# A change to a kernel

A Trainium2 kernel in Tile. Each change is traced through the code before it is run; then its result is given, and at the end why.

## The inputs

From the reference program:

~~~python
kernel_name = 'mk_metaformer_d2_conv_nchw128_67af74'
~~~

The reference program's inputs, by name, type and shape:

~~~text
x: float32 [4, 128, 128, 128]
L0_conv_w_off: float32 [18, 128, 3, 3]
L0_conv_w_conv: float32 [128, 128, 3, 3]
L0_ffn_router_w: float32 [128, 8]
L0_ffn_router_b: float32 [8]
L0_ffn_expert_w: float32 [8, 128, 128]
L0_ffn_expert_b: float32 [8, 128]
L1_conv_alphas: float32 [128, 128]
L1_conv_betas: float32 [128, 128]
L1_ffn_gate_w: float32 [64, 128]
L1_ffn_gate_b: float32 [64]
L1_ffn_weight1: float32 [64, 129, 512]
L1_ffn_weight2: float32 [64, 513, 128]
~~~

## The kernel

This version passes the check below. Parts that the changes do not touch are left out, as marked.

~~~python
from contextlib import ExitStack
import concourse.bass as bass
import concourse.tile as tile
from concourse import mybir
from concourse.masks import make_identity
from concourse._compat import with_exitstack
F32 = mybir.dt.float32
I32 = mybir.dt.int32
U32 = mybir.dt.uint32
AF = mybir.ActivationFunctionType
ALU = mybir.AluOpType
AX = mybir.AxisListType
PSUM = bass.MemoryType.PSUM
DRAM = bass.MemoryType.DRAM
P = 128
NB = 4
NTOK = P * P
E0 = 8
E1 = 64
RUNS = 64
HID = 512
NJ = HID // P
TOPK = 8
KEPT = TOPK // 2
EC = 4
NC = E1 // EC
LATE = NB - 1
TAPS = 9
EPS_C = 1e-6
EPS_T = 1e-5
RB = 8
CB = 16
TW = P + 1
TC = P + 2
OWN = 9
LEFT = (
# ... lines 37 to 42 left out
AHEAD = 7
BANKS = 6
BLOCK = 64
FILL = "fill"
DONE = "done"
class InOrder:
    def __init__(self, tc, engine):
        self.tc, self.engine = tc, engine
    def __getattr__(self, name):
        issue = getattr(self.engine, name)
        def issued(*args, **kwargs):
            return self.tc.keep_in_program_order(issue(*args, **kwargs))
        return issued
class Engines:
    def __init__(self, tc):
        nc = tc.nc
        self.tensor, self.vector = InOrder(tc, nc.tensor), InOrder(tc, nc.vector)
        self.scalar, self.gpsimd = InOrder(tc, nc.scalar), InOrder(tc, nc.gpsimd)
        self.sync = InOrder(tc, nc.sync)
class Turns:
    def __init__(self):
        self.slot = 0
        self.hop = 1
        self.routed = 0
        self.paused = False
        self.jobs = []
        self.filled = {}
    def start(self, job, wait=0, later=False):
        self.jobs.append([job, self.slot + wait, False, later])
    def resume(self, one):
        what = next(one[0], DONE)
        if what is DONE:
            self.jobs.remove(one)
            return False
        one[2] = what is FILL
        one[1] = self.slot + (0 if one[2] else what)
        return True
    def steps(self):
        for one in self.jobs[:]:
            while one[1] <= self.slot and not one[2]:
                if not self.resume(one):
                    break
    def fill(self):
        self.filled[self.slot] = self.filled.get(self.slot, 0) + 1
    def fills(self, spare):
        for one in sorted(self.jobs, key=lambda one: one[3]):
            while one[2]:
                taken = sum(self.filled.get(self.slot - i, 0) for i in range(self.hop))
                if taken + spare >= BANKS or self.filled.get(self.slot, 0) + 2 >= BANKS:
                    return
                self.fill()
                if not self.resume(one):
                    break
def row_groups():
    groups = []
    for g in range(31):
        y, z = 1 + 2 * g, 126 - 2 * g
        groups.append(([y, y + 1, z, z + 1], [3, 2, 1, 0], [(0, y, 2), (2, z, 2)]))
    groups.append(([63, 64, 65, 0], [2, 1, 0, 3], [(0, 63, 3), (3, 0, 1)]))
    return groups
def runs_of(runs, first, step):
    if len({n for _, _, n in runs}) > 1:
        return [(slice(s, s + n), first(y, n)) for s, y, n in runs]
    (_, y, n), (_, z, _) = runs
    ap = first(y, n)
    dims = list(ap.ap)
    return [
        (
            slice(0, 2 * n),
            bass.AP(ap.tensor, ap.offset, [dims[0], [(z - y) * step, 2]] + dims[1:]),
        )
    ]
# ... lines 115 to 131 left out
):
    nc = tc.nc
    out_cm = out.rearrange("b c h w -> b c (h w)")
    const = ctx.enter_context(tc.tile_pool(name="const", bufs=1))
    dram = ctx.enter_context(tc.tile_pool(name="dram", bufs=1, space=DRAM))
    ident = const.tile([P, P], F32, name="ident")
    make_identity(nc, ident)
    eps_c = const.tile([P, 1], F32, name="eps_c")
    nc.vector.memset(eps_c, EPS_C)
    eps_t = const.tile([P, 1], F32, name="eps_t")
    nc.vector.memset(eps_t, EPS_T)
    x2_d = [dram.tile([NTOK, P], F32, name=f"x2_d{b}") for b in range(NB)]
    def x2_cols(b):
        return x2_d[b].rearrange("(x y) c -> x (y c)", y=P)
    best = [const.tile([P, RUNS, TOPK], F32, name=f"best{i}") for i in range(2)]
    best_at = [const.tile([P, RUNS, TOPK], U32, name=f"best_at{i}") for i in range(2)]
    nmax = [const.tile([P, P // 4], F32, name=f"nmax{i}") for i in range(2)]
    esum = [const.tile([P, P // 4], F32, name=f"esum{i}") for i in range(2)]
    iota = const.tile([P, RUNS * TOPK], F32, name="iota")
    token = [const.tile([P, KEPT], F32, name=f"token{b}") for b in range(NB)]
    index = [const.tile([P, KEPT], I32, name=f"index{b}") for b in range(NB)]
    val = [const.tile([P, KEPT], F32, name=f"val{b}") for b in range(NB)]
    with ExitStack() as main:
        wts = main.enter_context(tc.tile_pool(name="wts", bufs=1))
        phase_a, sampling = (main.enter_context(ExitStack()) for _ in range(2))
        pa = phase_a.enter_context(tc.tile_pool(name="pa", bufs=2, side="right"))
        pt = phase_a.enter_context(tc.tile_pool(name="pt", bufs=1, side="right"))
        pb = main.enter_context(tc.tile_pool(name="pb", bufs=2))
        pw = sampling.enter_context(tc.tile_pool(name="pw", bufs=2))
        pg = sampling.enter_context(tc.tile_pool(name="pg", bufs=AHEAD))
        p_x = main.enter_context(tc.tile_pool(name="p_x", bufs=BANKS, space=PSUM))
        p_s = main.enter_context(tc.tile_pool(name="p_s", bufs=1, space=PSUM))
        tabs = main.enter_context(tc.tile_pool(name="tabs", bufs=2, space=DRAM))
        def bank(shape, name):
            return p_x.tile(shape, F32, name=name, tag="bank")
        eng = Engines(tc)
        turns = Turns()
        sums = p_s.tile([P, 4, P], F32, name="sums")
        spread = p_s.tile([P, 2, 4, 4 * TAPS], F32, name="spread")
        class Image:
            def __init__(self, b):
                self.b = b
                self.table = tabs.tile([TW * TC, 2 * P], F32, name=f"table{b}", tag="table")
                self.grid = self.table.rearrange("(i j) e -> i j e", j=TC)
                self.index = pw.tile([P, P, TAPS], I32, name=f"index{b}", tag="index")
                self.weight = {}
                self.xc = {}
                self.z = {}
                self.tails = {}
                self.read = self.normed = self.continued = self.sent = 0
                self.offsets = self.placed = 0
                self.left = 0
            def load(self, t):
                self.xc[t] = pa.tile([P, RB, P], F32, name="xc", tag="xc")
                eng.sync.dma_start(
                    out=self.xc[t], in_=x[self.b, :, t * RB : (t + 1) * RB, :]
                )
            def border(self):
                eng.sync.dma_start(
                    out=self.grid[0:P, 0 : TC : TC - 1, :],
                    in_=zeros.unsqueeze(1).to_broadcast([P, 2, 2 * P]),
                )
                eng.sync.dma_start(
                    out=self.grid[P:TW, 0 : TC : TC - 1, :],
                    in_=zeros[0:1].unsqueeze(1).to_broadcast([1, 2, 2 * P]),
                )
        first = Image(0)
        first.load(0)
        first.load(1)
        woff_sb = wts.tile([P, 3, 6 * TAPS], F32, name="woff_sb")
        nc.sync.dma_start(out=woff_sb, in_=w_off)
        wconv_sb = wts.tile([P, TAPS, P], F32, name="wconv_sb")
        nc.sync.dma_start(out=wconv_sb, in_=w_conv)
        rw_sb = wts.tile([P, E0], F32, name="rw_sb")
        nc.sync.dma_start(out=rw_sb, in_=router_w)
        rb_bc = wts.tile([P, E0], F32, name="rb_bc")
        nc.sync.dma_start(out=rb_bc, in_=router_b.unsqueeze(0).to_broadcast([P, E0]))
        ew_sb = wts.tile([P, E0, P], F32, name="ew_sb")
        nc.sync.dma_start(out=ew_sb, in_=expert_w.rearrange("e d c -> d e c"))
        eb_sb = wts.tile([4 * E0, 4, P], F32, name="eb_sb")
        nc.vector.memset(eb_sb, 0.0)
        for s in range(4):
            nc.sync.dma_start(out=eb_sb[s * E0 : (s + 1) * E0, s, :], in_=expert_b)
        zeros = wts.tile([P, 2 * P], F32, name="zeros")
        nc.vector.memset(zeros, 0.0)
        pads = [wts.tile([P, 4, P + 2], F32, name=f"pad{i}") for i in range(3)]
        for pad in pads:
            nc.vector.memset(pad, 0.0)
        aT_sb = wts.tile([P, P], F32, name="aT_sb")
        nc.sync.dma_start(out=aT_sb, in_=alphas)
        gwT_sb = wts.tile([P, 2 * E1], F32, name="gwT_sb")
        gb_sb = wts.tile([P, 1], F32, name="gb_sb")
        for h in range(2):
            nc.sync.dma_start(out=gwT_sb[:, h * E1 : (h + 1) * E1], in_=gate_w)
            nc.sync.dma_start(out=gb_sb[h * E1 : (h + 1) * E1], in_=gate_b.unsqueeze(1))
        flip = wts.tile([P, P], F32, name="flip")
        nc.gpsimd.memset(flip, 0.0)
# ... lines 229 to 238 left out
        iota_i = pb.tile([P, RUNS * TOPK], I32, name="iota_i", tag="junk", bufs=1)
        nc.gpsimd.iota(iota_i, pattern=[[1, RUNS * TOPK]], base=0, channel_multiplier=0)
        nc.vector.tensor_copy(iota, iota_i)
        by_i = wts.tile([P, CB, 3, 3], I32, name="by_i")
        nc.gpsimd.iota(by_i, pattern=[[1, CB], [1, 3], [0, 3]], base=0, channel_multiplier=0)
        by = wts.tile([P, CB, TAPS], F32, name="by")
        nc.vector.tensor_copy(by, by_i.rearrange("p y a b -> p y (a b)"))
        bx_i = wts.tile([P, 3, 3], I32, name="bx_i")
        nc.gpsimd.iota(bx_i, pattern=[[0, 3], [1, 3]], base=0, channel_multiplier=1)
        bx = wts.tile([P, TAPS], F32, name="bx")
        nc.vector.tensor_copy(bx, bx_i.rearrange("p a b -> p (a b)"))
        e_i = wts.tile([P, E0], I32, name="e_i")
        nc.gpsimd.iota(e_i, pattern=[[1, E0]], base=0, channel_multiplier=0)
        e_f = wts.tile([P, E0], F32, name="e_f")
        nc.vector.tensor_copy(e_f, e_i)
        def stats_tile(pool, n, tag):
            return pool.tile([P, n, 2], F32, name=f"{tag}_mv", tag=f"{tag}_mv")
        def stats(pool, src, mv, tag):
            st = pool.tile([P, 6], F32, name=f"{tag}_st", tag=f"{tag}_st")
            eng.vector.bn_stats(st, src)
            eng.vector.bn_aggr(mv, st)
        def scales(pool, mv, n, eps, tag):
            r = pool.tile([P, n], F32, name=f"{tag}_rs", tag=f"{tag}_rs")
            eng.scalar.activation(r, mv[:, :, 1], AF.Sqrt, bias=eps)
            yield 1
            eng.vector.reciprocal(r, r)
            nb = pool.tile([P, n], F32, name=f"{tag}_nb", tag=f"{tag}_nb")
            eng.vector.scalar_tensor_tensor(nb, mv[:, :, 0], -1.0, r, ALU.mult, ALU.mult)
            return r, nb
        def normalise(src, dst, n, rn):
            r, nb = rn
            for i in range(n):
                eng.scalar.activation(
                    dst(i), src(i), AF.Identity, bias=nb[:, i : i + 1], scale=r[:, i : i + 1]
                )
        def transposes(src, n, by=None):
            tr = bank([P, n, P], "tr")
            for i in range(n):
                if by is None:
                    eng.tensor.transpose(tr[:, i, :], src(i), ident)
                else:
                    eng.tensor.matmul(
                        tr[:, i, :], lhsT=src(i), rhs=by, is_transpose=True, start=True, stop=True
                    )
            return tr
        centre = wts.tile([P, P], F32, name="centre")
        eng.vector.tensor_scalar(centre, ident, -1.0 / P, None, ALU.add)
        for w in [rw_sb] + [ew_sb[:, 4 * h : 4 * h + 4, :] for h in range(2)]:
            pw_c = bank(list(w.shape), "centred")
            eng.tensor.matmul(pw_c, lhsT=centre, rhs=w, start=True, stop=True)
            eng.scalar.copy(w, pw_c)
        def block(im, t):
            while im.continued < t - 1 or im.sent < t - 1 or im.read < 2 * t:
                yield 1
            last = t == P // RB
            ent = pa.tile([P, RB + 1, P], F32, name=f"ent{im.b}_{t}", tag="ent")
            if t == 0:
# ... lines 296 to 298 left out
            else:
                if t == 0 and 0 not in im.xc:
                    im.load(0)
                xc = im.xc.pop(t)
                if (t + 1) * RB < P and t + 1 not in im.xc:
                    im.load(t + 1)
            im.tails[t] = ent[:, RB, :]
            halves = []
            def half(h):
                j = 2 * t + h
                yield FILL
                tr = transposes(lambda i: xc[:, 4 * h + i, :], 4)
                im.read += 1
                yield turns.hop
                raw = pa.tile([P, 4, P], F32, name="raw", tag="raw")
                eng.scalar.copy(raw, tr)
                yield 1
                mv = stats_tile(pa, 4, "a")
                for i in range(4):
                    stats(pa, raw[:, i, :], mv[:, i, :], "a")
                    if i == 1 and turns.hop > 1:
                        yield 1
                yield 1
                rn = yield from scales(pa, mv, 4, eps_c, "a")
                yield 1
                normalise(lambda i: raw[:, i, :], lambda i: ent[:, 1 + 4 * h + i, :], 4, rn)
                yield 1
                yield FILL
                tr = transposes(lambda i: ent[:, 1 + 4 * h + i, :], 4)
                halves.append(h)
                yield turns.hop
                pad = pads[j % 3]
                eng.scalar.copy(pad[:, :, 1 : P + 1], tr)
                yield 1
                yield FILL
                po = bank([6 * TAPS, 4, P], "po")
                for k in range(3):
                    eng.tensor.matmul(
                        po,
                        lhsT=woff_sb[:, k, :],
                        rhs=pad[:, :, k : k + P],
                        start=(k == 0),
                        stop=(k == 2),
                    )
                yield turns.hop
                os = pa.tile([6 * TAPS, 4, P], F32, name="os", tag="os")
                eng.scalar.copy(os, po)
                yield 1
                q, i0 = divmod(4 * j, CB)
                while im.offsets < j or im.placed < q - 1:
                    yield 1
                im.offsets = j + 1
                yield FILL
                tr = bank([P, 4, 6 * TAPS], "tr")
                for i in range(4):
                    eng.tensor.transpose(
                        tr[:, i, :], os[:, i, :], ident[0 : 6 * TAPS, 0 : 6 * TAPS]
                    )
                yield turns.hop
                if i0 == 0:
                    im.z[q] = pa.tile([P, CB + 2, 6 * TAPS], F32, name=f"z{im.b}_{q}", tag="z")
                    if q == 0:
                        eng.vector.memset(im.z[q][:, 0, :], 0.0)
                    else:
                        eng.scalar.copy(im.z[q - 1][:, CB + 1, :], tr[:, 0, :])
                eng.scalar.copy(im.z[q][:, 1 + i0 : 5 + i0, :], tr)
                if i0 == 0 and q > 0:
                    eng.scalar.copy(im.z[q][:, 0, :], im.z[q - 1][:, CB, :])
                    turns.start(positions(im, q - 1), 1)
                if 4 * j + 4 == P:
                    eng.vector.memset(im.z[q][:, CB + 1, :], 0.0)
                    turns.start(positions(im, q), 1)
            if not last:
                yield 1
                turns.start(half(0))
                yield turns.hop
                turns.start(half(1))
            while im.normed < t:
                yield 1
            if t > 0:
                eng.scalar.copy(ent[:, 0, :], im.tails.pop(t - 1))
                im.continued = t
            while not last and len(halves) < 2:
                yield 1
            im.normed = t + 1
            n = 1 if last else RB
            i0 = t * RB
            yield 1
            pairs = ent[:, 0:2, :].rearrange("p i c -> p (i c)").unsqueeze(1)
            pairs = bass.AP(
                pairs.tensor, pairs.offset, [pairs.ap[0], [P, n], [1, 2 * P]]
            )
            eng.sync.dma_start(
                out=im.grid[i0 : i0 + n, 1 : P + 1, :].rearrange("i x e -> x i e"), in_=pairs
            )
            im.sent = t + 1
            im.left -= 1
        def axis_of(pos, which):
            lo = pt.tile([P, CB, TAPS], F32, name=f"lo{which}", tag=f"lo{which}")
            li = pt.tile([P, CB, TAPS], I32, name=f"li{which}", tag="li")
            up = pt.tile([P, CB, TAPS], F32, name=f"up{which}", tag="up")
            w = pt.tile([P, 2, CB, TAPS], F32, name=f"w{which}", tag=f"w{which}")
# ... lines 401 to 407 left out
            yield 1
            eng.vector.tensor_tensor(w[:, 1], pos, lo, ALU.subtract)
            eng.vector.tensor_scalar(w[:, 0], w[:, 1], -1.0, 1.0, ALU.mult, ALU.add)
            yield 1
            return lo, w
        def positions(im, q):
            rows = slice(q * CB, (q + 1) * CB)
            z = im.z.pop(q).rearrange("p y (a o) -> p y a o", a=3)
            off = pt.tile([P, CB, 2 * TAPS], F32, name="off", tag="off")
            eng.vector.tensor_tensor(off, z[:, 0:CB, 0, :], z[:, 1 : CB + 1, 1, :], ALU.add)
            eng.vector.tensor_tensor(off, off, z[:, 2 : CB + 2, 2, :], ALU.add)
            im.placed = q + 1
            yield 1
            off = off.rearrange("p y (k d) -> p y k d", d=2)
            py = pt.tile([P, CB, TAPS], F32, name="py", tag="py")
            eng.vector.scalar_tensor_tensor(
                py, by, float(q * CB), off[:, :, :, 0], ALU.add, ALU.add
            )
            px = pt.tile([P, CB, TAPS], F32, name="px", tag="px")
            eng.vector.tensor_tensor(
                px, off[:, :, :, 1], bx.unsqueeze(1).to_broadcast([P, CB, TAPS]), ALU.add
            )
            yield 1
            ylo, wy = yield from axis_of(py, "y")
            xlo, wx = yield from axis_of(px, "x")
            eng.vector.scalar_tensor_tensor(xlo, ylo, float(TC), xlo, ALU.mult, ALU.add)
            eng.vector.tensor_copy(im.index[:, rows, :], xlo)
            im.weight[q] = pw.tile(
                [P, CB, TAPS, 4], F32, name=f"weight{im.b}_{q}", tag="weight", bufs=3 * P // CB // 2
            )
            for s in range(4):
                if s % 2 == 0:
                    yield 1
                eng.vector.tensor_tensor(
                    im.weight[q][:, :, :, s], wy[:, s % 2], wx[:, s // 2], ALU.mult
                )
            im.left -= 1
        def table_of(im, pitch):
            base = turns.slot
            im.left = P // RB + 1 + P // CB
            for t in range(P // RB + 1):
                while turns.slot < base + int(t * pitch):
                    yield 1
                turns.start(block(im, t))
        class Group:
            def __init__(self, im, number, rows, minus, runs):
                self.im, self.b, self.number = im, im.b, number
                self.rows, self.minus, self.runs = rows, minus, runs
            def begin(self):
                self.xg = pb.tile([P, 4, P], F32, name="xg", tag="xg")
                for s, rows in runs_of(
                    self.runs,
                    lambda y, n: x[self.b, :, y : y + n, :].rearrange("c y x -> c (y x)"),
                    P,
                ):
                    eng.sync.dma_start(
                        out=self.xg[:, s, :].rearrange("p s x -> p (s x)"), in_=rows
                    )
            def weights(self, parity):
                self.w = spread[:, parity]
                for s, y, n in self.runs:
                    while n:
                        c = min(n, CB - y % CB)
                        w = self.im.weight[y // CB][:, y % CB : y % CB + c]
                        eng.scalar.copy(
                            self.w[:, s : s + c], w.rearrange("p y k s -> p y (k s)")
                        )
                        s, y, n = s + c, y + c, n - c
            def convolved(self, k0, sT):
                yield 1
                if k0 == 0:
                    eng.tensor.matmul(sums, lhsT=ident, rhs=self.xg, start=True, stop=False)
                for i in range(3):
                    eng.tensor.matmul(
                        sums,
                        lhsT=wconv_sb[:, k0 + i, :],
                        rhs=sT[:, i],
                        start=False,
                        stop=(k0 + i + 1 == TAPS),
                    )
                    if i < 2:
                        yield 1
                if k0 + 3 == TAPS:
                    yield turns.hop
                    yield from mixed(self)
        class Row:
            def __init__(self, group, s):
                self.group, self.s = group, s
                self.y = group.rows[s]
        class Chunk:
            def __init__(self, row, k0):
                self.row, self.k0 = row, k0
                self.shared = k0 > 0
            def gather(self):
                self.g = pg.tile([P, 3, 4, P], F32, name="g", tag="g")
                for i in range(3):
                    k = self.k0 + i
                    eng.gpsimd.indirect_dma_start(
                        out=self.g[:, i].rearrange("p s c -> p (s c)"),
                        out_offset=None,
                        in_=self.row.group.im.table,
                        in_offset=bass.IndirectOffsetOnAxis(
                            ap=self.row.group.im.index[:, self.row.y, k : k + 1], axis=0
                        ),
                    )
            def weighted(self):
                n = 2 if self.shared else 3
                gf = self.g[:, 0:n].rearrange("p k s c -> p (k s) c")
                w = self.row.group.w[:, self.row.s, 4 * self.k0 : 4 * (self.k0 + n)]
                eng.vector.tensor_tensor(
                    gf, gf, w.unsqueeze(2).to_broadcast(list(gf.shape)), ALU.mult
                )
            def weighted_too(self):
                g, y = self.g[:, 2], self.row.y
                w = self.row.group.im.weight[y // CB]
                for v in range(4):
                    eng.scalar.activation(
                        g[:, v, :], g[:, v, :], AF.Copy, scale=w[:, y % CB, self.k0 + 2, v : v + 1]
                    )
            def summed(self):
                self.tr = bank([P, 3, P], "trg")
                for i in range(3):
                    for v in range(4):
                        eng.tensor.matmul(
                            self.tr[:, i, :],
                            lhsT=self.g[:, i, v, :],
                            rhs=ident,
                            is_transpose=True,
                            start=(v == 0),
                            stop=(v == 3),
                        )
            def moved(self):
                group, s = self.row.group, self.row.s
                if s == 0:
                    group.sT = pb.tile([P, 3, 4, P], F32, name="sT", tag="sT")
                eng.scalar.copy(group.sT[:, :, s, :], self.tr)
                if s == 3:
                    turns.start(group.convolved(self.k0, group.sT))
        exps = []
        def mixed(group):
            b, minus, runs = group.b, group.minus, group.runs
            x1T = pb.tile([P, 4, P], F32, name="x1T", tag="x1T", bufs=3)
# ... lines 550 to 554 left out
            x1 = pb.tile([P, 4, P], F32, name="x1", tag="x1", bufs=4)
# ... lines 556 to 567 left out
            rs = pb.tile([P, 4], F32, name="b_rs", tag="b_rs")
# ... lines 569 to 572 left out
            lg = pb.tile([P, 4, E0], F32, name="lg", tag="lg")
# ... lines 574 to 576 left out
            m8 = pb.tile([P, 4, E0], F32, name="m8", tag="m8")
            i8 = pb.tile([P, 4, E0], U32, name="i8", tag="i8")
            for s in range(4):
                eng.vector.max(out=m8[:, s, :], in_=lg[:, s, :])
            share = pb.tile([P, 4, 2], F32, name="share", tag="share")
            e2 = pb.tile([P, 4], F32, name="e2", tag="e2")
# ... lines 583 to 589 left out
            ix = pb.tile([P, 4, 2], F32, name="ix", tag="ix")
# ... lines 591 to 595 left out
            oh = pb.tile([P, 4, 2, E0], F32, name="oh", tag="oh")
# ... lines 597 to 609 left out
            gate = pb.tile([P, 4, E0], F32, name="gate", tag="gate")
            eng.vector.tensor_tensor(gate, oh[:, :, 0, :], oh[:, :, 1, :], ALU.add)
            scaled = pb.tile([P, 4, E0], F32, name="scaled", tag="scaled")
# ... lines 613 to 618 left out
            gT = pb.tile([4 * E0, P], F32, name="gT", tag="gT")
# ... lines 620 to 661 left out
            xn1 = pb.tile([P, 4, P], F32, name="xn1", tag="xn1", bufs=1)
# ... lines 663 to 667 left out
            xfT = pb.tile([P, 4, P], F32, name="xfT", tag="xfT", bufs=1)
# ... lines 669 to 677 left out
            x2 = pb.tile([P, 4, P], F32, name="x2", tag="x2", bufs=2)
# ... lines 679 to 689 left out
            tn2 = pb.tile([P, 4, P], F32, name="tn2", tag="tn2", bufs=1)
# ... lines 691 to 695 left out
            tn2T = pb.tile([P, 4, P], F32, name="tn2T", tag="tn2T", bufs=1)
# ... lines 697 to 705 left out
            lq = pb.tile([P, 4, P], F32, name="lq", tag="lq")
# ... lines 707 to 724 left out
        def exponentials():
            while exps:
                logits, low, total, image = exps.pop(0)
                eng.scalar.activation(logits, logits, AF.Exp, bias=low, accum_out=total)
                if image is not None:
                    turns.start(chosen(image), 1)
                if image == NB - 1:
                    turns.paused = False
        def chosen(b):
            p = b % 2
            small = lambda name, n=KEPT, dtype=F32: pb.tile([P, n], dtype, name=name, tag=name, bufs=1)
# ... lines 736 to 754 left out
            for k in range(KEPT):
                junk = pb.tile([P, RUNS * TOPK], F32, name="junk", tag="junk", bufs=1)
# ... lines 757 to 767 left out
            def floor_of(n):
                eng.vector.tensor_scalar(over, n[0], n[1], None, ALU.mult)
                eng.vector.tensor_copy(whole, over)
                eng.vector.tensor_copy(run, whole)
                eng.vector.tensor_tensor(over, run, over, ALU.is_gt)
                eng.vector.tensor_tensor(run, run, over, ALU.subtract)
# ... lines 774 to 791 left out
        known, pooled = set(), set()
        class Weights:
            def __init__(self, room):
                self.room, self.tiles, self.loaded = room, {}, 0
            def load(self, upto):
                while self.loaded < min(upto, 2 * NC):
                    i = self.loaded
                    layer, c = divmod(i, NC)
                    some = slice(c * EC, (c + 1) * EC)
                    if layer:
                        src = weight2[some, 0:HID, :].rearrange("e (p j) o -> p e (j o)", j=NJ)
                    else:
                        src = weight1[some, 0:P, :].rearrange("e d h -> d e h")
                    rooms = self.room(i)
                    if not isinstance(rooms, list):
                        rooms = [rooms]
                    e = 0
                    self.tiles[i] = []
                    for room in rooms:
                        n = room.shape[1]
                        eng.sync.dma_start(out=room, in_=src[:, e : e + n, :])
                        self.tiles[i] += [room[:, k, :] for k in range(n)]
                        e += n
                    self.loaded += 1
        class Experts:
            def __init__(self, bs, weights, depth, pace):
                self.bs, self.weights, self.depth, self.pace = bs, weights, depth, pace
                m = self.m = len(bs)
                self.given = late.tile([P, E1 * m + 32], F32, name="given", tag="given", bufs=1)
                eng.vector.memset(self.given, 0.0)
                self.units = late.tile([P, NJ, E1 * m + 32], F32, name="units", tag="units", bufs=1)
                eng.vector.memset(self.units[:, :, E1 * m :], 0.0)
                self.outT = late.tile([P, m, 2, E1], F32, name="outT", tag="outT", bufs=1)
                self.streams = depth
                self.tok, self.share, self.done = {}, {}, []
            def lead(self):
                return AHEAD + 2 if turns.hop > 1 else 0
            def start(self):
                turns.start(self.inputs(), later=True)
                turns.start(self.network(), later=True)
            def inputs(self):
                for b in self.bs:
                    yield from self.taken(b)
            def taken(self, b):
                while b not in known:
                    yield 1
                yield self.lead()
                tok = self.tok[b] = late.tile([P, KEPT, P], F32, name=f"tok{b}", tag=f"tok{b % LATE}", bufs=1)
                for k in range(KEPT):
                    eng.gpsimd.indirect_dma_start(
                        out=tok[:, k, :],
# ... lines 843 to 846 left out
                if self.lead():
                    yield 4
                mv = stats_tile(late, KEPT, "e")
                for k in range(KEPT):
                    stats(late, tok[:, k, :], mv[:, k, :], "e")
                yield 1
                rn = yield from scales(late, mv, KEPT, eps_t, "e")
                yield 1
                tn = late.tile([P, KEPT, P], F32, name="tn", tag="two")
                normalise(lambda k: tok[:, k, :], lambda k: tn[:, k, :], KEPT, rn)
                yield 1
                eng.vector.tensor_tensor(
                    tn, tn, val[b].unsqueeze(2).to_broadcast([P, KEPT, P]), ALU.mult
                )
                sum4 = late.tile([P, P], F32, name="sum4", tag="one")
                eng.vector.tensor_reduce(sum4, tn.rearrange("p k c -> p c k"), AX.X, ALU.add)
                yield 1
                yield FILL
                pk = bank([P, 2, E1], "pk")
                eng.tensor.transpose(pk.rearrange("p h e -> p (h e)"), sum4, ident)
                yield turns.hop
                z, m = self.bs.index(b), self.m
                eng.vector.tensor_reduce(
                    self.given[:, 0 : E1 * m].rearrange("p (e z) -> p e z", z=m)[:, :, z],
                    pk.rearrange("p h e -> p e h"),
                    AX.X,
# ... lines 873 to 875 left out
                share = self.share[b] = late.tile(
                    [P, KEPT, P], F32, name=f"share{b}", tag=f"share{b % LATE}", bufs=1
                )
                for k in range(KEPT):
                    wide = late.tile([P, P], F32, name="wide", tag="one")
                    eng.vector.tensor_copy(wide, token[b][:, k : k + 1].to_broadcast([P, P]))
                    yield 1
                    yield FILL
                    along = bank([P, P], "along")
                    eng.tensor.transpose(along, wide, ident)
                    yield turns.hop
                    same = late.tile([P, P, KEPT], F32, name="same", tag="two")
                    eng.vector.tensor_tensor(
                        same,
                        along.unsqueeze(2).to_broadcast([P, P, KEPT]),
                        token[b].unsqueeze(1).to_broadcast([P, P, KEPT]),
                        ALU.is_equal,
                    )
                    eng.vector.tensor_tensor(
                        same, same, val[b].unsqueeze(1).to_broadcast([P, P, KEPT]), ALU.mult
                    )
                    eng.vector.tensor_reduce(share[:, k, :], same, AX.X, ALU.add)
            def network(self):
                m, weights, done = self.m, self.weights, self.done
                while not pooled.issuperset(self.bs):
                    yield 1
                def first_layer(c):
                    while c not in weights.tiles:
                        yield 1
                    yield FILL
                    ph = bank([P, HID], "ph")
                    w1 = weights.tiles.pop(c)
                    for e in range(EC):
                        at = m * (c * EC + e)
                        eng.tensor.matmul(
                            ph[32 * e : 32 * e + 32, :],
                            lhsT=self.given[:, at : at + 32],
                            rhs=w1[e],
                            start=True,
                            stop=True,
                        )
                    yield turns.hop
                    weights.load(c + 1 + self.depth)
                    hidden = late.tile([P, HID], F32, name="hidden", tag="hidden")
                    eng.scalar.copy(hidden, ph)
                    yield 1
                    yield FILL
                    tr = bank([P, NJ, EC, 32], "trh")
                    for j in range(NJ):
                        eng.tensor.transpose(
                            tr[:, j].rearrange("p e z -> p (e z)"),
                            hidden.rearrange("q (p j) -> q j p", j=NJ)[:, j, :],
                            ident,
                        )
                    yield turns.hop
                    eng.vector.tensor_tensor(
                        self.units[:, :, m * c * EC : m * (c + 1) * EC].rearrange(
                            "p j (e z) -> p j e z", z=m
                        ),
                        tr[:, :, :, 0:m],
                        b1T[:, :, c * EC : (c + 1) * EC].unsqueeze(3).to_broadcast([P, NJ, EC, m]),
                        ALU.add,
                    )
                    done.append(c)
                def second_layer(c):
                    while NC + c + 1 not in weights.tiles:
                        yield 1
                    yield FILL
                    po = bank([P, 2, P], "po2")
                    for i in range(2):
                        w2 = weights.tiles.pop(NC + c + i)
                        for j in range(NJ):
                            for e in range(EC):
                                at = m * ((c + i) * EC + e)
                                eng.tensor.matmul(
                                    po[32 * e : 32 * e + 32, i, :],
                                    lhsT=self.units[:, j, at : at + 32],
                                    rhs=w2[e][:, j * P : (j + 1) * P],
                                    start=(j == 0),
                                    stop=(j == NJ - 1),
                                )
                    yield turns.hop
                    weights.load(NC + c + 2 + self.depth)
                    outs = late.tile([P, 2, P], F32, name="outs", tag="two")
                    eng.scalar.copy(outs, po)
                    yield 1
                    yield FILL
                    pt2 = bank([P, 2, EC, 32], "pt2")
                    for i in range(2):
                        eng.tensor.transpose(
                            pt2[:, i].rearrange("p e z -> p (e z)"), outs[:, i, :], ident
                        )
                    yield turns.hop
                    some = slice(c * EC, (c + 2) * EC)
                    for h in range(2):
# ... lines 971 to 975 left out
                        )
                    done.append(c)
                for c in range(NC):
                    turns.start(first_layer(c), later=True)
                    yield self.pace
                while len(done) < NC:
                    yield 1
                some = self.units[:, :, 0 : E1 * m]
                eng.scalar.activation(some, some, AF.Gelu)
                yield 1
                for c in range(0, NC, 2):
                    turns.start(second_layer(c), later=True)
                    yield 2 * self.pace
                while len(done) < NC + NC // 2:
                    yield 1
                for b in self.bs:
                    turns.start(self.give(b), later=True)
                    yield self.pace
                while len(done) < NC + NC // 2 + m:
                    yield 1
                tiles = [(b, t) for b in self.bs for t in range(P // RB)]
                for i in range(self.streams):
                    turns.start(self.sent(tiles[i :: self.streams]), later=True)
            def give(self, b):
                tok, share = self.tok[b], self.share[b]
                yield FILL
                px = bank([P, P], "px")
                eng.tensor.transpose(
                    px, self.outT[:, self.bs.index(b)].rearrange("p h e -> p (h e)"), ident
                )
                yield turns.hop
                outs = late.tile([P, P], F32, name="outs", tag="one")
                eng.scalar.copy(outs, px)
                yield 1
                yield FILL
                four = bank([P, KEPT, P], "four")
                for k in range(KEPT):
                    eng.tensor.matmul(
                        four[:, k, :], lhsT=share[:, k, :], rhs=outs, start=True, stop=True
                    )
                yield turns.hop
# ... lines 1017 to 1027 left out
                if self.lead():
                    yield 3
                self.done.append(b)
            def sent(self, tiles):
                for b, t in tiles:
                    while turns.paused:
                        yield 1
                    io = self.weights.room(t % self.streams)
                    xt, ob = io[:, 0:2, :], io[:, 2:4, :]
                    some = slice(t * RB * P, (t + 1) * RB * P)
                    eng.sync.dma_start(
                        out=xt.rearrange("p i c -> p (i c)"), in_=x2_cols(b)[:, some]
                    )
                    done = []
                    def part(g):
                        yield FILL
                        pf = bank([P, HID], "pf")
                        for i in range(4):
                            some = slice(i * P, (i + 1) * P)
                            eng.tensor.transpose(pf[:, some], xt[:, g, some], ident)
                        yield turns.hop
                        if g == 0:
                            eng.scalar.copy(ob[:, g, :], pf)
                        else:
                            eng.vector.tensor_copy(ob[:, g, :], pf)
                        done.append(g)
                    if self.lead():
                        yield 2
                    for g in range(2):
                        turns.start(part(g), later=True)
                    while len(done) < 2:
                        yield 1
                    if self.lead():
                        yield 1
                    (eng.sync if self.lead() else eng.scalar).dma_start(
                        out=out_cm[b, :, some], in_=ob.rearrange("p i x -> p (i x)")
                    )
        groups = row_groups()
        slots = len(groups) * 12
        total = NB * slots
        images = {0: first}
        first.border()
        turns.start(table_of(first, pitch=5))
        while turns.jobs:
            turns.steps()
            turns.fills(0)
            turns.slot += 1
        def biases():
            for whole, bias, to, n in (
                (HID, weight1[:, P, :], b1T, NJ),
                (P, weight2[:, HID, :], b2T.unsqueeze(1), 1),
            ):
                rows = late.tile([E1, whole], F32, name="rows", tag="hidden")
                eng.sync.dma_start(out=rows, in_=bias)
                yield 3
                yield FILL
                pbt = bank([P, n, E1], "pbt")
                for j in range(n):
                    eng.tensor.transpose(
                        pbt[:, j, :],
                        rows.rearrange("e (p j) -> e j p", j=n)[:, j, :],
                        ident[:E1, :E1],
                    )
                yield turns.hop
                eng.vector.tensor_copy(to, pbt)
        def in_turn():
            for b in range(NB):
                for number, (rows_of, minus, runs) in enumerate(groups):
                    if b in images and images[b].left:
                        raise ValueError("a table is late")
                    group = Group(images[b], number, rows_of, minus, runs)
                    group.begin()
                    four = [Row(group, s) for s in range(4)]
                    for k0 in range(0, TAPS, 3):
                        for row in four:
                            chunk = Chunk(row, k0)
# ... lines 1104 to 1107 left out
        turns.hop = 2
# ... lines 1109 to 1111 left out
        while n < total + 3 or turns.jobs:
            turns.slot = start + n
            b, k = divmod(n, slots)
            if k == 0 and b + 1 < NB:
                images[b + 1] = Image(b + 1)
                images[b + 1].border()
                pitch = (slots - AHEAD - BLOCK) / (P // RB)
                turns.start(table_of(images[b + 1], pitch))
            if n + 1 < total:
# ... lines 1121 to 1132 left out
            if n == LATE * slots:
                phase_a.close()
                late = main.enter_context(tc.tile_pool(name="late", bufs=2, side="right"))
                b1T = late.tile([P, NJ, E1], F32, name="b1T", tag="b1T", bufs=1)
                b2T = late.tile([P, E1], F32, name="b2T", tag="b2T", bufs=1)
                turns.start(biases(), later=True)
                room = lambda i: late.tile([P, EC, HID], F32, name="w", tag="w")
# ... lines 1140 to 1149 left out
            if n == total + 2:
                turns.hop = 1
                sampling.close()
                own = main.enter_context(tc.tile_pool(name="own", bufs=OWN))
                def room(i):
                    i %= OWN + len(LEFT)
                    if i < OWN:
                        return own.tile([P, EC, HID], F32, name="w", tag="w")
                    return [
                        pb.tile([P, n, HID], F32, name="w", tag=tag, bufs=bufs)
                        for tag, n, bufs in LEFT[i - OWN]
                    ]
# ... lines 1162 to 1164 left out
def kernel(**inputs):
# ... lines 1166 to 1168 left out
    w_off = inputs["L0_conv_w_off"].transpose(1, 3, 2, 0).reshape(P, 3, 6 * TAPS)
# ... lines 1170 to 1186 left out
    for name, a in given.items():
        a = np.ascontiguousarray(a)
        arrays[f"in_{name}"] = a
        args.append(
            nc.dram_tensor(
# ... lines 1192 to 1194 left out
    args.append(nc.dram_tensor("out_0", (NB, P, P, P), F32, kind="ExternalOutput").ap())
# ... lines 1196 to 1200 left out
~~~

## The check

Each version is built for the chip and then run in the instruction-level simulator with its race detector on. The run must end, and the outputs must be finite and agree with the reference within bounds. A version can fail by a data race, a semaphore race, a deadlock, NaN or inf, wrong values, a read of memory that it has not written, or a refusal by the build. The simulator fills memory that was never written with NaN and refuses most reads of bytes that still belong to an earlier tile. Tile gives a tile its slot at its first write; tiles of one tag take their slots in the order in which the code first writes them, while other ready work may be reordered; a deadlock over slots is found when the kernel is built. The race detector takes semaphore waits and drains, with what follows from them, as order. Queue order serves between TensorE's matmuls and transposes, except in the row-tile case below; on another engine it does not order a compute instruction's write after an earlier compute instruction's read, whatever the distance. It also counts as data races, when nothing orders them, two engines on one PSUM bank and 32-partition quadrant, reads included; two matmuls from different row tiles of one tiling mode into one bank and quadrant; and two Pool instructions in which different Q7 cores both read or both write the same 16 partitions, the cores being counted from each operand's start partition. A wait on an engine's compute instruction covers its earlier compute instructions. Most reads of SBUF or PSUM bytes last written under another tensor's name are refused, padding included.

## Change 1, to the kernel above

~~~diff
--- before.py
+++ after.py
@@ -179,7 +179,7 @@
                 self.z = {}
                 self.tails = {}
                 self.read = self.normed = self.continued = self.sent = 0
-                self.offsets = self.placed = 0
+                self.offsets = self.placed = self.known = 0
                 self.left = 0
             def load(self, t):
                 self.xc[t] = pa.tile([P, RB, P], F32, name="xc", tag="xc")
@@ -198,8 +198,9 @@
         first = Image(0)
         first.load(0)
         first.load(1)
-        woff_sb = wts.tile([P, 3, 6 * TAPS], F32, name="woff_sb")
-        nc.sync.dma_start(out=woff_sb, in_=w_off)
+        woff_sb = wts.tile([P, 3, P // 2], F32, name="woff_sb")
+        nc.vector.memset(woff_sb, 0.0)
+        nc.sync.dma_start(out=woff_sb[:, :, 0 : 6 * TAPS], in_=w_off)
         wconv_sb = wts.tile([P, TAPS, P], F32, name="wconv_sb")
         nc.sync.dma_start(out=wconv_sb, in_=w_conv)
         rw_sb = wts.tile([P, E0], F32, name="rw_sb")
@@ -214,7 +215,7 @@
             nc.sync.dma_start(out=eb_sb[s * E0 : (s + 1) * E0, s, :], in_=expert_b)
         zeros = wts.tile([P, 2 * P], F32, name="zeros")
         nc.vector.memset(zeros, 0.0)
-        pads = [wts.tile([P, 4, P + 2], F32, name=f"pad{i}") for i in range(3)]
+        pads = [wts.tile([P, 4, P + 2], F32, name=f"pad{i}") for i in range(4)]
         for pad in pads:
             nc.vector.memset(pad, 0.0)
         aT_sb = wts.tile([P, P], F32, name="aT_sb")
@@ -303,7 +304,7 @@
                 if (t + 1) * RB < P and t + 1 not in im.xc:
                     im.load(t + 1)
             im.tails[t] = ent[:, RB, :]
-            halves = []
+            halves, padded = [], []
             def half(h):
                 j = 2 * t + h
                 yield FILL
@@ -327,32 +328,36 @@
                 tr = transposes(lambda i: ent[:, 1 + 4 * h + i, :], 4)
                 halves.append(h)
                 yield turns.hop
-                pad = pads[j % 3]
-                eng.scalar.copy(pad[:, :, 1 : P + 1], tr)
+                eng.scalar.copy(pads[j % 4][:, :, 1 : P + 1], tr)
+                padded.append(h)
+            def offsets():
+                while len(padded) < 2:
+                    yield 1
                 yield 1
                 yield FILL
-                po = bank([6 * TAPS, 4, P], "po")
+                po = bank([P, 4, P], "po")
                 for k in range(3):
-                    eng.tensor.matmul(
-                        po,
-                        lhsT=woff_sb[:, k, :],
-                        rhs=pad[:, :, k : k + P],
-                        start=(k == 0),
-                        stop=(k == 2),
-                    )
+                    for h in range(2):
+                        eng.tensor.matmul(
+                            po[h * P // 2 : (h + 1) * P // 2],
+                            lhsT=woff_sb[:, k, :],
+                            rhs=pads[(2 * t + h) % 4][:, :, k : k + P],
+                            start=(k == 0),
+                            stop=(k == 2),
+                        )
                 yield turns.hop
-                os = pa.tile([6 * TAPS, 4, P], F32, name="os", tag="os")
+                os = pa.tile([P, 4, P], F32, name="os", tag="os", bufs=1)
                 eng.scalar.copy(os, po)
                 yield 1
-                q, i0 = divmod(4 * j, CB)
-                while im.offsets < j or im.placed < q - 1:
-                    yield 1
-                im.offsets = j + 1
+                q, i0 = divmod(RB * t, CB)
+                while im.offsets < t or im.placed < q - 1:
+                    yield 1
+                im.offsets = t + 1
                 yield FILL
-                tr = bank([P, 4, 6 * TAPS], "tr")
+                tr = bank([P, 4, 2, P // 2], "tr")
                 for i in range(4):
                     eng.tensor.transpose(
-                        tr[:, i, :], os[:, i, :], ident[0 : 6 * TAPS, 0 : 6 * TAPS]
+                        tr[:, i].rearrange("p h o -> p (h o)"), os[:, i, :], ident
                     )
                 yield turns.hop
                 if i0 == 0:
@@ -360,12 +365,15 @@
                     if q == 0:
                         eng.vector.memset(im.z[q][:, 0, :], 0.0)
                     else:
-                        eng.scalar.copy(im.z[q - 1][:, CB + 1, :], tr[:, 0, :])
-                eng.scalar.copy(im.z[q][:, 1 + i0 : 5 + i0, :], tr)
+                        eng.scalar.copy(im.z[q - 1][:, CB + 1, :], tr[:, 0, 0, 0 : 6 * TAPS])
+                eng.scalar.copy(
+                    im.z[q][:, 1 + i0 : 1 + i0 + RB, :].rearrange("p (h i) o -> p h i o", h=2),
+                    tr[:, :, :, 0 : 6 * TAPS].rearrange("p i h o -> p h i o"),
+                )
                 if i0 == 0 and q > 0:
                     eng.scalar.copy(im.z[q][:, 0, :], im.z[q - 1][:, CB, :])
                     turns.start(positions(im, q - 1), 1)
-                if 4 * j + 4 == P:
+                if RB * t + RB == P:
                     eng.vector.memset(im.z[q][:, CB + 1, :], 0.0)
                     turns.start(positions(im, q), 1)
             if not last:
@@ -373,6 +381,7 @@
                 turns.start(half(0))
                 yield turns.hop
                 turns.start(half(1))
+                turns.start(offsets())
             while im.normed < t:
                 yield 1
             if t > 0:
@@ -411,6 +420,8 @@
             yield 1
             return lo, w
         def positions(im, q):
+            while im.known < q:
+                yield 1
             rows = slice(q * CB, (q + 1) * CB)
             z = im.z.pop(q).rearrange("p y (a o) -> p y a o", a=3)
             off = pt.tile([P, CB, 2 * TAPS], F32, name="off", tag="off")
@@ -441,6 +452,7 @@
                 eng.vector.tensor_tensor(
                     im.weight[q][:, :, :, s], wy[:, s % 2], wx[:, s // 2], ALU.mult
                 )
+            im.known = q + 1
             im.left -= 1
         def table_of(im, pitch):
             base = turns.slot
@@ -852,7 +864,7 @@
                 yield 1
                 rn = yield from scales(late, mv, KEPT, eps_t, "e")
                 yield 1
-                tn = late.tile([P, KEPT, P], F32, name="tn", tag="two")
+                tn = late.tile([P, KEPT, P], F32, name="tn", tag="two", bufs=3)
                 normalise(lambda k: tok[:, k, :], lambda k: tn[:, k, :], KEPT, rn)
                 yield 1
                 eng.vector.tensor_tensor(
@@ -884,7 +896,7 @@
                     along = bank([P, P], "along")
                     eng.tensor.transpose(along, wide, ident)
                     yield turns.hop
-                    same = late.tile([P, P, KEPT], F32, name="same", tag="two")
+                    same = late.tile([P, P, KEPT], F32, name="same", tag="two", bufs=3)
                     eng.vector.tensor_tensor(
                         same,
                         along.unsqueeze(2).to_broadcast([P, P, KEPT]),
@@ -916,7 +928,7 @@
                         )
                     yield turns.hop
                     weights.load(c + 1 + self.depth)
-                    hidden = late.tile([P, HID], F32, name="hidden", tag="hidden")
+                    hidden = late.tile([P, HID], F32, name="hidden", tag="two", bufs=3)
                     eng.scalar.copy(hidden, ph)
                     yield 1
                     yield FILL
@@ -956,7 +968,7 @@
                                 )
                     yield turns.hop
                     weights.load(NC + c + 2 + self.depth)
-                    outs = late.tile([P, 2, P], F32, name="outs", tag="two")
+                    outs = late.tile([P, 2, P], F32, name="outs", tag="two", bufs=3)
                     eng.scalar.copy(outs, po)
                     yield 1
                     yield FILL
@@ -1077,7 +1089,7 @@
                 (HID, weight1[:, P, :], b1T, NJ),
                 (P, weight2[:, HID, :], b2T.unsqueeze(1), 1),
             ):
-                rows = late.tile([E1, whole], F32, name="rows", tag="hidden")
+                rows = late.tile([E1, whole], F32, name="rows", tag="two", bufs=3)
                 eng.sync.dma_start(out=rows, in_=bias)
                 yield 3
                 yield FILL
~~~

### Trace

1. Hunks in order.
 - `Image`: new counter `known`.
 - `woff_sb`: [P,3,54] becomes [P,3,64], memset to zero, then a DMA into columns 0:54.
 - `pads`: three become four.
 - `block`: new list `padded`. `half` ends after the pad copy into `pads[j % 4]`. A new job `offsets` runs once per block.
 - `offsets`: `po` [P,4,P] takes six interleaved matmuls on partitions 0–63 and 64–127. `os` [P,4,P] gets bufs=1, and `tr` is [P,4,2,64]. The copies into `z` are re-indexed, and the gates count blocks.
 - `positions`: waits on `im.known`, and sets it at its end.
 - `late` pool: `tn`, `same`, `hidden`, `outs` and `rows` all use tag `two` with bufs=3. The printed uses of tag `hidden` go.

2. Weight padding. Do columns 54–63 of `lhsT=woff_sb[:, k, :]` hold anything unwritten? `nc.vector.memset(woff_sb, 0.0)` covers all 192 words per partition. The DMA overwrites [P,3,54] from `w_off`, reshaped to (P,3,54). Tile orders the overlapping writes. Rows 54–63 and 118–127 of `po` come out as zeros.

3. PSUM groups. `po[h * P // 2 : (h + 1) * P // 2]` gives 0:64 and 64:128, and 4×128 fp32 fills one 2 KiB bank. Both groups are open at once, in order k=0 h=0, k=0 h=1, k=1 h=0 and so on. Can the start of h=1 wipe the bits of h=0? The Trainium skill (PSUM — Partial Sum Buffer) limits the clear to the bank on the quadrants written. The h=0 group has quadrants 0–1 and h=1 has 2–3, so neither touches the other. Both contract over 128 partitions, so they differ in column tile and share the row tile. The race over row tiles does not arise. Output starts 0 and 64 are legal column positions.

4. Indices. Transposing `os[:, i, :]` ([128,128], full `ident`) gives, at pixel x, column h*64+o, which is `tr[:, i, h, o]`. The image row inside the block is 4h+i. The destination `(h i) o -> h i o` with h=2 places row 4h+i, and the source permuted to `p h i o` agrees. Each side has three free dimensions. For even t, i0=0 fills z rows 1–8; for odd t, i0=8 fills rows 9–16. Row 17 of the earlier z comes from `tr[:, 0, 0, 0 : 6 * TAPS]`, the first row of block 2q. Row 0 comes from row `CB`=16 of the earlier z, written at t=2q-1. At t=0 row 0 is memset. At t=15, `RB * t + RB == P` is 128, so row 17 is memset and positions(7) starts. All 18 rows of every z are written before the reads.

5. Pads. Can `half` of block t+2 overwrite a pad before `offsets` of t reads it? Blocks t and t+2 share pads: 0,1 then 2,3 then 0,1. For the first image hop=1 and pitch=5. With a block resumed at slot s:
 - half(0) transposes at s+2 and copies its pad at s+9;
 - half(1) copies its pad at s+10;
 - `offsets`, after half(1) in the job list, sees two at s+10;
 - it issues `po` at s+11, `os` at s+12, `tr` at s+13 and z at s+14.
 Block t+2 copies its first pad at s+19, eight slots after the read. With hop=2 the printed pitch is (384-7-64)/16, about 19.6, so two blocks are about 39 slots apart against a chain near 20. Fills per block fall from eight to six, so starvation is not made worse. Edge columns stay zero, because copies write only `1 : P + 1` and the memset loop covers the fourth pad.

6. `os` with one slot. Can the copy for block t+1 come before the transposes of block t, leaving a slot whose reader is later? On the unblocked path, os(t) is read at s+13 and os(t+1) is written at s+17. The gate `im.placed < q - 1` could hold os(t) longer. It needs positions(q-2) begun, which is started by offsets(2q-2) and resumed at s(2q-2)+15, that is s(2q)+5. The check is at s(2q)+13, leaving eight slots of slack.

7. Does the new `known` wait eat that slack? `positions` has two yields, at least two in each `axis_of`, and two in the weight loop: eight slots, plus twice any hidden in `axis_of`. The part of `axis_of` left out is not guessed at. At one extra yield D=10, equal to the ten-slot spacing of q, and no lag builds. At two extra, D=12 and the lag grows two per q. Positions(5) then starts ten slots late, offsets(14) waits two slots to s+15, and os(15) is still written at s+17. Only larger hidden counts would reach the reader. For later images the spacing is about 39 slots, so the slack is wide.

8. Does `known` stall for ever? Positions(q-1) sets `im.known = q`, it starts earlier, and it waits only for its predecessor. Positions(0) passes at once. Positions(7) starts five slots after positions(6) and now waits, so tiles of `pt` with one slot are not interleaved. z(q) is made after `placed >= q-1`, when positions(q-2) has issued its reads, so two z slots hold. For "a table is late": the last full block begins near slot 293 and ends its chain about 35 slots later, well before about 377.

9. Tag `two`. Could four tiles be live, the first with its reader issued later? `rows` come one after another at the start of the last image, and `tn` only after lead 9, the gather and a further 4. `same` is written and fully read in one resume. `hidden` had two slots of its own; two `hidden` plus one `same` make three, the case when `network` runs beside the tail of `taken`. `outs` begins only after `len(done)` reaches NC, when every `hidden` has been read. All printed uses say bufs=3. Each reader takes only bytes its own tile wrote: `rows` uses 64 partitions in full, `outs` its 1 KiB.

10. Space. Per partition, `pads` adds 2,080 bytes, `woff_sb` 96 with slots rounded up to 32 bytes, and `os` drops 2,048: net 128 in the first phase. In `late`, tag `hidden` frees 4,096 and `two` adds 2,048, so the late phase also grows by 128. A rough sum of the printed tiles in the late phase is close to 208 KiB (212,992 bytes). Tiles in left-out lines (`mixed`, `chosen`) prevent an exact total, so this stays a small risk. After `sampling.close()` the growth is the same 128.

11. Weighing. Column-tile accumulation, indices, pads, z and the shared tag all close. The riskiest new access is the single `os` slot, closed by the five-slot pitch against the one-slot hold. What remains is the 128-byte growth near the limit and the unseen yields in `axis_of`. The forecast is a pass.

Verdict before the run: it passes the check (chance of passing: 80 in 100).

### Result

The version passed the check. It also gave the right result on a Trainium2 chip.

## Why change 1 passed

A near version deadlocked:

~~~text
DeadlockException: Deadlock detected!
Tile px_1925 (needed by I-1926, InstTensorTensor from kernel.py::54) is waiting for a slot of tag 'px' (without tag= or offset=, a tile's tag is its name) of pool 'pt' (bufs=1); all of that tag's slots are held by px_1880.
If the tiles on a line above must be live at the same time, raise bufs= for their tag or give some of them another tag.
  line 1205, in kernel: with tile.TileContext(nc) as tc:
~~~

From that version to this one:

~~~diff
--- before.py
+++ after.py
@@ -180,5 +180,5 @@
                 self.tails = {}
                 self.read = self.normed = self.continued = self.sent = 0
-                self.offsets = self.placed = 0
+                self.offsets = self.placed = self.known = 0
                 self.left = 0
             def load(self, t):
@@ -421,4 +421,6 @@
             return lo, w
         def positions(im, q):
+            while im.known < q:
+                yield 1
             rows = slice(q * CB, (q + 1) * CB)
             z = im.z.pop(q).rearrange("p y (a o) -> p y a o", a=3)
@@ -451,4 +453,5 @@
                     im.weight[q][:, :, :, s], wy[:, s % 2], wx[:, s // 2], ALU.mult
                 )
+            im.known = q + 1
             im.left -= 1
         def table_of(im, pitch):
~~~

The fragile place is the end of the first image. `turns.start(positions(im, q - 1), 1)` at t=14 starts positions(6). `if RB * t + RB == P:` at t=15 starts positions(7), five slots later there and about 20 slots later in the other images. Each takes `py`, `px` and more from `pt`, where `bufs=1`.

The message gives the rule: `px_1925` waits for the only slot of tag `px`, held by `px_1880`. In `positions`, `px` is written before `yield from axis_of(py, "y")` and is still read by `axis_of(px, "x")`, after further yields. If a second job writes its `px` between those points, the write waits for a release that depends on readers issued after it. The Vector instructions go through `keep_in_program_order`, so neither can move. That the holder and the waiter are positions(6) and positions(7) of one image is likely; the message does not name the jobs.

The cure is `while im.known < q:` at the head of `positions`, with `im.known = q + 1` after the last weight write. A successor issues nothing until its predecessor has issued every read of its tiles, so each single slot can be released. The new wait cannot stall for ever: positions(0) passes at once, and each later job waits only for a job started earlier. The run passed, and the chip gave the right result.

The trace in hindsight. The forecast was right. Step 8 decided it: positions(7) starts five slots after positions(6) and `known` keeps the one-slot tiles apart.

Step 5, "copies its first pad at s+19, eight slots after the read", is false. `im.sent < t - 1` holds block t+2 until s+11, so it is s+20, nine slots after. Step 6's "s(2q)+5" and "eight slots of slack" become s(2q)+4 and nine, and its "os(t+1) is written at s+17" holds for even t; for odd t it is s+18. Step 7's "ten-slot spacing" is 11, so at D=12 "the lag grows two per q" should be one, and "ten slots late" five. Positions(5) would then begin at s+9, before the check at s+13, so "offsets(14) waits two slots to s+15" is false as well: it would not wait.

Step 7 rested on left-out lines of `axis_of`. Step 10's 208 KiB total was a rough guess; the pass settles space and the `os` slot.

To carry over. When a change alters how far apart generator jobs start, check whether two jobs sharing `bufs=1` tags can interleave at their yields, writing the next tile before the last reader of the previous one is issued; look hardest at the final pair, which starts closer together.
